# Four-head graph attention with residual add and layer normalization

A Trainium2 kernel in raw Bass, and a series of changes to it. Each change is traced through the code, then its result is given.

The kernel handles 4096 nodes as four chunks of 1024 output rows, each worked through in 32 groups: four heads times eight groups of four neighbour tiles. The sync engine loads adjacency half-rows, the vector engine turns them into fp8 in `convert`, the tensor engine transposes them into two PSUM buffers `tr` in `turn_words`, and `store_edges` on the scalar or vector queue writes them into one of two halves of `edges`, at groups fixed by `convert_at`, `turn_at` and `store_at`. For each group the scalar engine, joined by the vector engine in four groups of five, compares scores into `above`, the vector engine forms `imat` and, in two groups of three, `jmat`, and the tensor engine multiplies these masks (`edges` itself where there is no `jmat`) with exponentially weighted features held as three bf16 parts, accumulating in six PSUM banks seeded from `meanw`. `join` reads the banks of each head, and `finish` divides, adds the residual and normalizes. The engine queues are ordered against each other only by semaphore counts such as `group_summed`, `i_ready`, `words_turned`, `stored_act` and `stored_dve`.

## The reference

~~~python
import numpy as np
import jax
import jax.numpy as jnp
def _softmax(x, axis=-1):
    return jax.nn.softmax(x, axis=axis)
def _gelu(x):
    return jax.nn.gelu(x, approximate=True)
def _silu(x):
    return jax.nn.silu(x)
def _sigmoid(x):
    return jax.nn.sigmoid(x)
def _layernorm(x, axis=-1, eps=1e-05):
    m = jnp.mean(x, axis=axis, keepdims=True)
    v = jnp.var(x, axis=axis, keepdims=True)
    return (x - m) / jnp.sqrt(v + eps)
def _scatter_add(tgt, idx, src, axis=0):
    return tgt.at[idx].add(src)
def _segment_sum(src, seg, n):
    return jax.ops.segment_sum(src, seg, n)
kernel_name = 'mk_adj_resnorm_d1_adj_r2_04494c'
def setup_inputs(seed: int=0):
    np.random.seed(seed)
    _w = jnp.asarray
    def _rec_inputs():
        import jax
        import jax.numpy as jnp
        _gk = jax.random.key(seed)
        x = -0.001003 + 1 * jax.random.normal(jax.random.fold_in(_gk, 1), (4096, 128), jnp.float32)
        _a = jax.random.bernoulli(jax.random.fold_in(_gk, 2), 0.00390625, (4096, 4096))
        adj = _a.astype(jnp.int32)
        return (x, adj)
    x, adj = _rec_inputs()
    def _L0_gnn_setup():
        import jax, jax.numpy as jnp
        import numpy as np
        IN_FEATURES = 128
        OUT_FEATURES = 128
        N_HEADS = 4
        N_HIDDEN = OUT_FEATURES // N_HEADS
        N_NODES = 3072
        SLOPE = 0.01
        MASK_VAL = -9000000000000000.0
        key = jax.random.key(seed)
        k1, k2, k3, k4 = jax.random.split(key, 4)
        h = jax.random.normal(k1, (N_NODES, IN_FEATURES), dtype=jnp.float32)
        adj_mat = jax.random.randint(k2, (N_NODES, N_NODES), 0, 2, dtype=jnp.int32)
        W = jax.random.normal(k3, (IN_FEATURES, N_HIDDEN * N_HEADS), dtype=jnp.float32) * (1.414 * np.sqrt(2.0 / (IN_FEATURES + N_HIDDEN * N_HEADS)))
        a = jax.random.normal(k4, (N_HEADS, 2 * N_HIDDEN, 1), dtype=jnp.float32) * (1.414 * np.sqrt(2.0 / (2 * N_HIDDEN + 1)))
        return {'h': h, 'adj_mat': adj_mat, 'W': W, 'a': a}
    _L0_gnn_all = _L0_gnn_setup()
    _L0_gnn_in = {k: v for k, v in _L0_gnn_all.items() if k in ('W', 'a')}
    del _L0_gnn_all
    return {'x': x, 'adj': adj, 'L0_gnn_W': _L0_gnn_in['W'], 'L0_gnn_a': _L0_gnn_in['a']}
def reference(x, adj, L0_gnn_W, L0_gnn_a):
    import jax
    import jax.numpy as jnp
    def _L0_gnn_ref(h, adj_mat, W, a):
        import jax, jax.numpy as jnp
        import numpy as np
        IN_FEATURES = 128
        OUT_FEATURES = 128
        N_HEADS = 4
        N_HIDDEN = OUT_FEATURES // N_HEADS
        N_NODES = 3072
        SLOPE = 0.01
        MASK_VAL = -9000000000000000.0
        n_nodes = h.shape[0]
        ht = (h @ W).reshape(n_nodes, N_HEADS, N_HIDDEN).transpose(1, 0, 2)
        src = jnp.einsum('hnd,hd->hn', ht, a[:, :N_HIDDEN, 0])
        tgt = jnp.einsum('hnd,hd->hn', ht, a[:, N_HIDDEN:, 0])
        e = src[:, :, None] + tgt[:, None, :]
        e = jnp.where(e >= 0, e, SLOPE * e)
        e = jnp.where(adj_mat[None, :, :] > 0, e, MASK_VAL)
        attn = jax.nn.softmax(e, axis=-1)
        h_prime = jnp.einsum('hnm,hmd->hnd', attn, ht)
        return h_prime.transpose(1, 0, 2).reshape(n_nodes, OUT_FEATURES)
    x = _layernorm(x + _L0_gnn_ref(x, adj, L0_gnn_W, L0_gnn_a), axis=-1)
    return x
_drawn_inputs = setup_inputs
def setup_inputs(seed=0):
    import zlib
    import numpy as np
    out = dict(_drawn_inputs(seed))
    spreads = {}
    factors = {}
    for name, (base, spread) in spreads.items():
        noise = np.random.default_rng([zlib.crc32(name.encode()), seed]).standard_normal(out[name].shape)
        drawn = base * np.exp(spread * noise) if base else spread * noise
        out[name] = jnp.asarray(drawn.astype(out[name].dtype))
    for name, factor in factors.items():
        out[name] = (out[name] * factor).astype(out[name].dtype)
    return out
~~~

## The kernel

This version passes the check below.

~~~python
import concourse.bass as bass
from concourse import mybir
from contextlib import ExitStack
def graph_attention_residual_norm(
    nc: bass.Bass,
    x: bass.AP,
    adj: bass.AP,
    W: bass.AP,
    a: bass.AP,
    score_rows: bass.AP,
    out: bass.AP,
):
    fp32 = mybir.dt.float32
    bf16 = mybir.dt.bfloat16
    fp8 = mybir.dt.float8e4
    i32 = mybir.dt.int32
    u32 = mybir.dt.uint32
    u8 = mybir.dt.uint8
    ALU = mybir.AluOpType
    ACT = mybir.ActivationFunctionType
    AX = mybir.AxisListType
    N, F = x.shape
    H = a.shape[0]
    D = F // H
    K = D + 1
    PARTS = 3
    KP = PARTS * K
    P = 128
    R = 2
    B = N // (P * R)
    T = B * R
    GT = 4
    GB = GT // R
    G = T // GT
    CH = 1024
    NCH = N // CH
    NT = CH // P
    HB = B // 2
    HALF = N // 2
    STEPS = 2 * NT
    GROUPS = H * G
    ALLG = NCH * GROUPS
    ACC = 6
    PER = 2
    BANK = 512
    NB_ACC = NT // PER
    READS = NB_ACC // 2
    DVE_TILES = (1, 1, 1, 1, 0)
    BY_MATMUL = (0, 0, 1)
    ACT_STORES = tuple(range(0, STEPS, 2))
    CONVERT_FROM, CONVERT_SPAN = 0, GROUPS - 6
    TURN_LAG = 0
    CONVERT_FROM_0, CONVERT_SPAN_0 = 10, GROUPS - 11
    DVE_STORE_LAG, ACT_STORE_LAG = 4, 6
    JOIN_AT = 2
    FINISH_AT = (4, 6)
    X_AT = 10
    SROW_AFTER = 6
    FIRST_CONVERT = (0, 0, 1, 1, 2, 2, 3, 3)
    FIRST_TURN = (0, 0, 1, 1, 2, 2, 3, 3)
    FIRST_STORE = (2, 2, 3, 3, 4, 4, 5, 5)
    SPLIT_AT = (None, 1, 4, 7)
    SPLIT_DVE_LAG, SPLIT_ACT_LAGS = 2, (5, 7, 8)
    BIG = float(2 ** 60)
    TINY = float(2.0 ** -100)
    EPS = 1e-5
    CSLOTS, ISLOTS, JSLOTS = 4, 3, 3
    EDGE, I_SHIFT = -0.125, 5
    XSUMS = N // BANK
    HALF_STEPS = NT
    PROJ_CONVERT = {2: 1, 8: 2, 13: 3}
    PROJ_TURN = {4: 0, 9: 1, 14: 2}
    PROJ_STORE = {7: 0, 12: 1}
    EARLY = HALF_STEPS
    convert_at, turn_at, store_at = {}, {}, {}
    for k in range(EARLY, STEPS):
        i = k - EARLY
        convert_at.setdefault(FIRST_CONVERT[i], []).append(k)
        turn_at.setdefault(FIRST_TURN[i], []).append(k)
        store_at.setdefault(FIRST_STORE[i], []).append(k)
    for k in range(STEPS, NCH * STEPS):
        c, i = k // STEPS, k % STEPS
        start, span = (CONVERT_FROM_0, CONVERT_SPAN_0) if c == 1 else (CONVERT_FROM, CONVERT_SPAN)
        at = (c - 1) * GROUPS + start + i * span // (STEPS - 1)
        convert_at.setdefault(at, []).append(k)
        turn_at.setdefault(at + TURN_LAG, []).append(k)
        needed = c * GROUPS + (0 if i < HALF_STEPS else G // 2)
        by = (at + ACT_STORE_LAG, needed + 1) if i in ACT_STORES else (at + DVE_STORE_LAG, needed - 1)
        store_at.setdefault(min(by), []).append(k)
    def dve_tiles(g):
        return DVE_TILES[g % len(DVE_TILES)]
    def j_by_matmul(g):
        return bool(BY_MATMUL[g % len(BY_MATMUL)])
    def act_stores(k):
        return k < STEPS or k % STEPS in ACT_STORES
    def stores_before(k, by_act):
        return sum(act_stores(i) == by_act for i in range(k))
    act_before = [0]
    dve_before = [0]
    j_groups = [g for g in range(ALLG) if not j_by_matmul(g)]
    j_before = [0]
    for g in range(ALLG):
        act_before.append(act_before[-1] + GT - dve_tiles(g))
        dve_before.append(dve_before[-1] + dve_tiles(g))
        j_before.append(j_before[-1] + (not j_by_matmul(g)))
    def bank_of(s, j):
        return ((s % H) * NB_ACC + j) % ACC
    def reads_before(s, j):
        had = [(s0, j0) for s0 in range(s) for j0 in range(NB_ACC) if bank_of(s0, j0) == bank_of(s, j)]
        return had[-1][0] * READS + had[-1][1] // 2 + 1 if had else None
    ctx = ExitStack()
    with ctx:
        def sb(name, shape, dt):
            return ctx.enter_context(nc.sbuf_tensor(name, shape, dt))
        def pb(name, shape, dt):
            return ctx.enter_context(nc.psum_tensor(name, shape, dt))
        def sem(name):
            return ctx.enter_context(nc.semaphore(name))
        adj_rows = sb("adj_rows", [P, 2, HALF], i32)
        edge_rows = sb("edge_rows", [P, 2, HALF], fp8)
        edges = sb("edges", [P, 2, G, GB * CH * R], u8)
        above = sb("above", [P, CSLOTS, GB * CH * R], u8)
        ij = sb("ij", [P, ISLOTS + JSLOTS, GB * CH * R], u8)
        imat, jmat = ij[:, 0:ISLOTS, :], ij[:, ISLOTS:, :]
        weights = sb("weights", [P, T + 1, H, 2 * KP], bf16)
        srow = sb("srow", [P, 2, CH], fp32)
        heads = sb("heads", [P, NT, H, K], fp32)
        joined = sb("joined", [P, NT, 2, K], fp32)
        y = sb("y", [P, NT, F], fp32)
        rden = sb("rden", [P, NT, H], fp32)
        stats = sb("stats", [P, NT, 6], fp32)
        moments = sb("moments", [P, NT, 2], fp32)
        rstd = sb("rstd", [P, NT], fp32)
        power = sb("power", [P, NT], fp32)
        ident = sb("ident", [P, P], fp32)
        ident16 = sb("ident16", [P, P], bf16)
        ones = sb("ones", [P, P], bf16)
        onesf = sb("onesf", [H, P], fp32)
        wraw = sb("wraw", [P, F], fp32)
        avec = sb("avec", [P, H, 2, D], fp32)
        wprod = sb("wprod", [P, H, 2, D], fp32)
        wa = sb("wa", [P, 2, H], fp32)
        wx = sb("wx", [P, H * K + H], fp32)
        xsum = sb("xsum", [P, XSUMS], fp32)
        t = sb("t", [P, T, H], fp32)
        tneg = sb("tneg", [P, T, H], fp32)
        tbig = sb("tbig", [P, T, H], fp32)
        eA = sb("eA", [P, T, H], fp32)
        eB = sb("eB", [P, T, H], fp32)
        ab = sb("ab", [P, T, H, 2], fp32)
        tmax = sb("tmax", [P, H], fp32)
        tcol = sb("tcol", [H, 1], fp32)
        tdiag = sb("tdiag", [H, H], fp32)
        tall = sb("tall", [P, H], fp32)
        meanw = sb("meanw", [P, H, K], fp32)
        split = sb("split", [P, T * K], fp32)
        s_all = sb("s_all", [P, H, T], fp32)
        s_turned = sb("s_turned", [H * T, P], fp32)
        early = edges[:, 1, :, :].rearrange("p g c -> p (g c)").bitcast(fp32)
        WIDE = H * K + H
        features = early[:, 0:T * WIDE].rearrange("p (t c) -> p t c", t=T)
        h1 = features[:, :, 0:H * K].rearrange("p t (h k) -> p t h k", h=H)
        unsplit = [early[:, T * WIDE + i * T * K:T * WIDE + (i + 1) * T * K] for i in range(3)] + [split[:, :]]
        xq = above[:, :, :].rearrange("p s c -> p (s c)").bitcast(fp32)[:, 0:T * F].rearrange(
            "p (b r f) -> p b r f", b=B, r=R)
        xT = ij[:, :, :].rearrange("p s c -> p (s c)").bitcast(fp32)[:, 0:T * F]
        def split_a(h):
            return unsplit[h % 2].rearrange("p (t k) -> p t k", k=K)
        def split_b(h):
            return unsplit[2 + h % 2].rearrange("p (t k) -> p t k", k=K)
        def part_of(h, side, part):
            return weights[:, 0:T, h, side * KP + part * K:side * KP + (part + 1) * K]
        acc_all = pb("acc_all", [P, ACC, PER, BANK // PER], fp32)
        acc = acc_all[:, :, :, 0:2 * KP]
        tr = [pb(f"tr{i}", [P, 2 * BANK], bf16) for i in range(2)]
        def columns(i, j):
            first = (i // R) * CH * R + i % R
            if j is None:
                return slice(first, first + CH * R - R + 1, R)
            return slice(first + j * P * R, first + (j + 1) * P * R - R + 1, R)
        def start_bank(u):
            return acc_all[:, u % ACC, :, :].rearrange("p j c -> p (j c)")
        U_XT = 0
        U_PROJ = U_XT + N // BANK
        U_S = U_PROJ + T // 2
        U_MEAN = U_S + 1
        U_TMAX = U_MEAN + 1
        U_TALL = U_TMAX + 1
        U_ALL = U_TALL + 1
        VECTOR_READS = tuple(range(U_PROJ + 1, U_S, 2)) + (U_MEAN, U_TMAX, U_TALL)
        x_in = [sem(f"x_in{i}") for i in range(2)]
        w_in, a_in, y_in = sem("w_in"), sem("a_in"), sem("y_in")
        adj_in = [sem(f"adj_in{i}") for i in range(2)]
        srow_in = [sem(f"srow_in{i}") for i in range(2)]
        s_out, y_out = sem("s_out"), sem("y_out")
        ident_ready, consts_ready = sem("ident_ready"), sem("consts_ready")
        pool_chain = sem("pool_chain")
        dve_chain = sem("dve_chain")
        wx_ready = sem("wx_ready")
        start_filled = sem("start_filled")
        start_read_act = sem("start_read_act")
        start_read_dve = sem("start_read_dve")
        s_ready = sem("s_ready")
        tmax_ready, tdiag_ready = sem("tmax_ready"), sem("tdiag_ready")
        t_ready = sem("t_ready")
        exp_in, exp_done = sem("exp_in"), sem("exp_done")
        a_residual1, a_residual2 = sem("a_residual1"), sem("a_residual2")
        b_product = sem("b_product")
        b_residual1, b_residual2 = sem("b_residual1"), sem("b_residual2")
        b_high = sem("b_high")
        a_middle, b_middle = sem("a_middle"), sem("b_middle")
        a_split, b_split = sem("a_split"), sem("b_split")
        mean_split = sem("mean_split")
        rows_converted = sem("rows_converted")
        words_turned = sem("words_turned")
        stored_act, stored_dve = sem("stored_act"), sem("stored_dve")
        act_above, dve_above = sem("act_above"), sem("dve_above")
        i_ready, j_ready = sem("i_ready"), sem("j_ready")
        group_summed = sem("group_summed")
        sums_read = sem("sums_read")
        rden_ready, added = sem("rden_ready"), sem("added")
        moments_ready, rstd_ready, y_normed = sem("moments_ready"), sem("rstd_ready"), sem("y_normed")
        def store_place(k):
            c, n, half = k // STEPS, k % NT, k // NT % 2
            blocks = edges[:, c % 2, :, :].rearrange("p g (b x) -> p (g b) x", b=GB)
            return blocks[:, half * HB:(half + 1) * HB, n * P * R:(n + 1) * P * R]
        def start_was_read(eng, u):
            by_dve = sum(v <= u for v in VECTOR_READS)
            if u in VECTOR_READS:
                eng.wait_ge(start_read_dve, by_dve)
            else:
                eng.wait_ge(start_read_act, u + 1 - by_dve)
        def heads_are_split(eng):
            eng.wait_ge(exp_in, 2)
            eng.wait_ge(a_split, H)
            eng.wait_ge(b_split, H)
        def was_stored(eng, k):
            eng.wait_ge(stored_act if act_stores(k) else stored_dve, stores_before(k + 1, act_stores(k)))
        block = ctx.enter_context(nc.Block())
        x_tiles = x.rearrange("(b q r) f -> q b (r f)", q=P, r=R)
        x_rows = x.rearrange("(c b q r) f -> c q b r f", c=NCH, q=P, r=R)
        out_rows = out.rearrange("(c b q r) f -> c q b r f", c=NCH, q=P, r=R)
        y_rows = y[:, :, :].rearrange("p (b r) f -> p b r f", r=R)
        adj_tiles = adj.rearrange("(b q r) m -> b r q m", q=P, r=R)
        @block.sync
        def _(sp):
            for i in range(2):
                sp.dma_start(xq[:, i * HB:(i + 1) * HB, :, :].rearrange("p b r f -> p b (r f)"),
                             x_tiles[:, i * HB:(i + 1) * HB, :]).then_inc(x_in[i], 16)
            sp.dma_start(wraw[:, :], W).then_inc(w_in, 16)
            sp.dma_start(avec[:, :, :, :].rearrange("p h k d -> p (h k d)"),
                         a.rearrange("h e o -> (h e o)").partition_broadcast(P)).then_inc(a_in, 16)
            def load_adj(k):
                if k >= 2:
                    sp.wait_ge(rows_converted, k - 1)
                n, half = k // STEPS * NT + k % NT, k // NT % 2
                sp.dma_start(adj_rows[:, k % 2, :],
                             adj_tiles[n // R, n % R, :, half * HALF:(half + 1) * HALF]).then_inc(adj_in[k % 2], 16)
            def load_srow(s):
                c, h = s // H, s % H
                if s >= 2:
                    sp.wait_ge(act_above, act_before[(s - 1) * G])
                    sp.wait_ge(dve_above, dve_before[(s - 1) * G])
                sp.dma_start(srow[:, s % 2, :],
                             score_rows[h, c * CH:(c + 1) * CH].partition_broadcast(P)).then_inc(srow_in[s % 2], 16)
            for k in range(SROW_AFTER):
                load_adj(k)
            sp.wait_ge(s_out, 16)
            load_srow(0)
            load_srow(1)
            for k in range(SROW_AFTER, EARLY + 2):
                load_adj(k)
            sp.dma_start(y_rows, x_rows[0]).then_inc(y_in, 16)
            for g in range(ALLG):
                c, gc, s = g // GROUPS, g % GROUPS, g // G
                if g % G == 0 and s >= 1 and s + 1 < NCH * H:
                    load_srow(s + 1)
                for k in convert_at.get(g, ()):
                    if k + 2 < NCH * STEPS:
                        load_adj(k + 2)
                if gc == X_AT and c:
                    sp.wait_ge(y_normed, c)
                    sp.dma_start(out_rows[c - 1], y_rows).then_inc(y_out, 16)
                    sp.wait_ge(y_out, 16 * c)
                    sp.dma_start(y_rows, x_rows[c]).then_inc(y_in, 16)
            sp.wait_ge(y_normed, NCH)
            sp.dma_start(out_rows[NCH - 1], y_rows).then_inc(y_out, 16)
            sp.wait_ge(y_out, 16 * NCH)
        @block.gpsimd
        def _(pool):
            made = [0]
            def link(ins):
                made[0] += 1
                ins.then_inc(pool_chain, 1)
                pool.wait_ge(pool_chain, made[0])
            link(pool.memset(ident[:, :], 0.0))
            pool.affine_select(out=ident[:, :], in_=ident[:, :], compare_op=ALU.not_equal, fill=1.0,
                               base=0, pattern=[[-1, P]], channel_multiplier=1).then_inc(ident_ready, 1)
            pool.wait_ge(ident_ready, 1)
            link(pool.tensor_copy(ident16[:, :], ident[:, :]))
            link(pool.memset(ones[:, :], 1.0))
            link(pool.memset(power[:, :], -0.5))
            link(pool.memset(meanw[:, :, :], 0.0))
            pool.memset(onesf[:, :], 1.0).then_inc(consts_ready, 1)
            pool.wait_ge(exp_done, 2)
            link(pool.tensor_scalar(eB[:, :, :], eB[:, :, :], -1.0, 0.0, ALU.mult, ALU.add))
            for h in range(H):
                if h >= 2:
                    pool.wait_ge(b_split, h - 1)
                pool.tensor_tensor(split_b(h), h1[:, :, h, :],
                                   eB[:, :, h:h + 1].broadcast_to([P, T, K]), ALU.mult).then_inc(b_product, 1)
                for part in range(2):
                    pool.wait_ge((b_high, b_middle)[part], h + 1)
                    pool.tensor_tensor(split_b(h), split_b(h), part_of(h, 1, part),
                                       ALU.subtract).then_inc((b_residual1, b_residual2)[part], 1)
            for c in range(NCH):
                pool.wait_ge(moments_ready, c + 1)
                link(pool.tensor_scalar(rstd[:, :], moments[:, :, 1], 1.0, EPS, ALU.mult, ALU.add))
                pool.tensor_tensor(rstd[:, :], rstd[:, :], power[:, :], ALU.pow).then_inc(rstd_ready, 1)
        @block.scalar
        def _(act):
            def store_edges(k):
                act.wait_ge(words_turned, k + 1)
                c = k // STEPS
                if c == 1:
                    heads_are_split(act)
                if c >= 2:
                    act.wait_ge(group_summed, (c - 1) * GROUPS)
                act.copy(store_place(k).bitcast(fp32), tr[k % 2][:, :].bitcast(fp32).rearrange("p (b n) -> p b n", b=HB)
                         ).then_inc(stored_act, 1)
            for k in range(N // BANK):
                act.wait_ge(start_filled, U_XT + k + 1)
                nc.scalar.activation(xT[:, k * BANK:(k + 1) * BANK], start_bank(U_XT + k), ACT.Identity,
                                     accum_out=xsum[:, k:k + 1]).then_inc(start_read_act, 1)
            for p in range(T // 2):
                if p % 2 == 0:
                    act.wait_ge(start_filled, U_PROJ + p + 1)
                    act.copy(features[:, 2 * p:2 * p + 2, :].rearrange("p t c -> p (t c)"),
                             start_bank(U_PROJ + p)[:, 0:2 * WIDE]).then_inc(start_read_act, 1)
                if p in PROJ_STORE:
                    store_edges(PROJ_STORE[p])
            act.wait_ge(start_filled, U_S + 1)
            act.copy(s_turned[:, :], start_bank(U_S)[:, 0:P]).then_inc(start_read_act, 1)
            start_was_read(act, U_S)
            act.dma_start(score_rows.rearrange("h (t q) -> (h t) q", q=P), s_turned[:, :]).then_inc(s_out, 16)
            for k in range(len(PROJ_STORE), 4):
                store_edges(k)
            act.wait_ge(exp_in, 1)
            nc.scalar.activation(eA[:, :, :], eA[:, :, :], ACT.Exp).then_inc(exp_done, 1)
            nc.scalar.activation(eB[:, :, :], eB[:, :, :], ACT.Exp, scale=0.01).then_inc(exp_done, 1)
            act.wait_ge(exp_in, 2)
            nc.scalar.activation(ab[:, :, :, :], ab[:, :, :, :], ACT.Exp).then_inc(exp_done, 1)
            def split_head(h, part):
                act.wait_ge((b_product, b_residual1, b_residual2)[part], h + 1)
                act.copy(part_of(h, 1, part), split_b(h)).then_inc((b_high, b_middle, b_split)[part], 1)
                if part < PARTS - 1:
                    act.wait_ge((a_residual1, a_residual2)[part], h + 1)
                    act.copy(part_of(h, 0, part + 1), split_a(h)).then_inc((a_middle, a_split)[part], 1)
            store_edges(4)
            split_head(0, 0)
            store_edges(5)
            split_head(0, 1)
            store_edges(6)
            split_head(0, 2)
            store_edges(7)
            act.wait_ge(t_ready, 1)
            for g in range(ALLG):
                c, gc, h, b, s = g // GROUPS, g % GROUPS, g // G % H, g % G, g // G
                if b == 0:
                    act.wait_ge(srow_in[s % 2], 16 * (s // 2 + 1))
                if g >= CSLOTS:
                    act.wait_ge(i_ready, g - CSLOTS + 1)
                for i in range(GT - dve_tiles(g)):
                    nc.scalar.activation(above[:, g % CSLOTS, columns(i, None)], srow[:, s % 2, :], ACT.Sigmoid,
                                         bias=tbig[:, b * GT + i, h:h + 1], scale=BIG).then_inc(act_above, 1)
                for k in store_at.get(g, ()):
                    if act_stores(k):
                        store_edges(k)
                for hs in range(1, H):
                    for part in range(PARTS):
                        if g == SPLIT_AT[hs] + SPLIT_ACT_LAGS[part]:
                            split_head(hs, part)
        @block.vector
        def _(dve):
            made = [0]
            def link(ins):
                made[0] += 1
                ins.then_inc(dve_chain, 1)
                dve.wait_ge(dve_chain, made[0])
            def convert(k):
                dve.wait_ge(adj_in[k % 2], 16 * (k // 2 + 1))
                if k >= 2:
                    dve.wait_ge(words_turned, k - 1)
                nc.vector.tensor_scalar(edge_rows[:, k % 2, :], adj_rows[:, k % 2, :], 0.0, EDGE,
                                        ALU.is_gt, ALU.mult, saturate=False).then_inc(rows_converted, 1)
            def store_edges(k):
                dve.wait_ge(words_turned, k + 1)
                c = k // STEPS
                if c == 1:
                    heads_are_split(dve)
                if c >= 2:
                    dve.wait_ge(group_summed, (c - 1) * GROUPS)
                nc.vector.tensor_copy(store_place(k).bitcast(u32), tr[k % 2][:, :].bitcast(u32).rearrange("p (b n) -> p b n", b=HB)
                                      ).then_inc(stored_dve, 1)
            dve.wait_ge(w_in, 16)
            dve.wait_ge(a_in, 16)
            w3 = wraw[:, :].rearrange("p (h d) -> p h d", h=H)
            link(nc.vector.tensor_tensor(wprod[:, :, :, :], w3.unsqueeze(2).broadcast_to([P, H, 2, D]),
                                         avec[:, :, :, :], ALU.mult))
            link(nc.vector.tensor_reduce(wa[:, :, :].rearrange("p k h -> p h k"), wprod[:, :, :, :], AX.X, ALU.add))
            by_head = wx[:, 0:H * K].rearrange("p (h k) -> p h k", h=H)
            nc.vector.tensor_copy(by_head[:, :, 0:D], w3)
            nc.vector.tensor_copy(by_head[:, :, D], wa[:, 1, :])
            nc.vector.tensor_copy(wx[:, H * K:], wa[:, 0, :]).then_inc(wx_ready, 1)
            convert(0)
            for p in range(T // 2):
                if p % 2:
                    dve.wait_ge(start_filled, U_PROJ + p + 1)
                    nc.vector.tensor_copy(features[:, 2 * p:2 * p + 2, :].rearrange("p t c -> p (t c)"),
                                          start_bank(U_PROJ + p)[:, 0:2 * WIDE]).then_inc(start_read_dve, 1)
                if p in PROJ_CONVERT:
                    convert(PROJ_CONVERT[p])
            start_was_read(dve, U_S - 1)
            start_was_read(dve, U_S - 2)
            nc.vector.tensor_copy(s_all[:, :, :].rearrange("p h t -> p t h"),
                                  features[:, :, H * K:]).then_inc(s_ready, 1)
            link(nc.vector.tensor_copy(t[:, :, :], h1[:, :, :, D]))
            nc.vector.tensor_reduce(tmax[:, :], t[:, :, :].rearrange("p t h -> p h t"), AX.X,
                                    ALU.max).then_inc(tmax_ready, 1)
            nc.vector.memset(h1[:, :, :, D], 1.0)
            dve.wait_ge(consts_ready, 1)
            dve.wait_ge(start_filled, U_MEAN + 1)
            link(nc.vector.tensor_scalar(meanw[0:XSUMS, :, :].rearrange("p h k -> p (h k)"),
                                         start_bank(U_MEAN)[0:XSUMS, 0:H * K], TINY, None,
                                         ALU.mult))
            link(nc.vector.memset(meanw[0:XSUMS, :, D], TINY * (N // XSUMS)))
            dve.wait_ge(start_filled, U_TMAX + 1)
            link(nc.vector.tensor_reduce(tcol[:, :], start_bank(U_TMAX)[0:H, 0:P], AX.X, ALU.max))
            nc.vector.tensor_scalar(tdiag[:, :], ident[0:H, 0:H], tcol[:, :], None,
                                    ALU.mult).then_inc(tdiag_ready, 1)
            dve.sem_inc(start_read_dve, 2)
            nc.vector.tensor_scalar(tneg[:, :, :], t[:, :, :], -1.0, None, ALU.mult)
            nc.vector.tensor_scalar(tbig[:, :, :], t[:, :, :], BIG, None, ALU.mult).then_inc(t_ready, 1)
            both = weights[:, T, :, :].rearrange("p h (z c k) -> p h z c k", z=2, k=K)
            for part in range(PARTS):
                link(nc.vector.tensor_copy(both[:, :, :, part, :], meanw[:, :, :].unsqueeze(2).broadcast_to([P, H, 2, K])))
                if part < PARTS - 1:
                    link(nc.vector.tensor_tensor(meanw[:, :, :], meanw[:, :, :], both[:, :, 0, part, :], ALU.subtract))
            nc.vector.sem_inc(mean_split, 1)
            dve.wait_ge(start_filled, U_TALL + 1)
            nc.vector.tensor_copy(tall[:, :], start_bank(U_TALL)[:, 0:H]).then_inc(start_read_dve, 1)
            dve.wait_ge(start_read_dve, len(VECTOR_READS))
            for to in (eA, eB):
                last = nc.vector.tensor_tensor(to[:, :, :], t[:, :, :],
                                               tall[:, :].unsqueeze(1).broadcast_to([P, T, H]), ALU.subtract)
            last.then_inc(exp_in, 1)
            dve.wait_ge(start_filled, U_S + 1)
            s_th = s_all[:, :, :].rearrange("p h t -> p t h")
            link(nc.vector.tensor_tensor(s_th, s_th, tall[:, :].unsqueeze(1).broadcast_to([P, T, H]),
                                         ALU.add))
            nc.vector.tensor_scalar(ab[:, :, :, 0], s_th, 0.99, 0.0, ALU.mult, ALU.min)
            nc.vector.tensor_scalar(ab[:, :, :, 1], s_th, -0.99, 0.0, ALU.mult,
                                    ALU.min).then_inc(exp_in, 1)
            def compare(g):
                h, b, s = g // G % H, g % G, g // G
                n = dve_tiles(g)
                if n and b < 2:
                    dve.wait_ge(srow_in[s % 2], 16 * (s // 2 + 1))
                if n and g >= CSLOTS:
                    dve.wait_ge(i_ready, g - CSLOTS + 1)
                for i in range(GT - n, GT):
                    nc.vector.tensor_scalar(above[:, g % CSLOTS, columns(i, None)], srow[:, s % 2, :],
                                            tneg[:, b * GT + i, h:h + 1], None, ALU.is_ge).then_inc(dve_above, 1)
            def split_head(h, part):
                if part == 0:
                    if h >= 2:
                        dve.wait_ge(a_split, h - 1)
                    link(nc.vector.tensor_tensor(split_a(h), h1[:, :, h, :],
                                                 eA[:, :, h:h + 1].broadcast_to([P, T, K]), ALU.mult))
                    link(nc.vector.tensor_copy(part_of(h, 0, 0), split_a(h)))
                else:
                    dve.wait_ge(a_middle, h + 1)
                nc.vector.tensor_tensor(split_a(h), split_a(h), part_of(h, 0, part),
                                        ALU.subtract).then_inc((a_residual1, a_residual2)[part], 1)
            convert(4)
            dve.wait_ge(exp_done, 1)
            split_head(0, 0)
            convert(5)
            split_head(0, 1)
            convert(6)
            convert(7)
            def make_i(g):
                c, b = g // GROUPS, g % G
                dve.wait_ge(act_above, act_before[g + 1])
                dve.wait_ge(dve_above, dve_before[g + 1])
                if g % GROUPS in (0, G // 2):
                    steps = STEPS * c + (HALF_STEPS if g % GROUPS == 0 else STEPS)
                    dve.wait_ge(stored_act, stores_before(steps, True))
                    if stores_before(steps, False):
                        dve.wait_ge(stored_dve, stores_before(steps, False))
                if g == 0:
                    dve.wait_ge(start_filled, U_ALL)
                if g >= ISLOTS:
                    dve.wait_ge(group_summed, g - ISLOTS + 1)
                nc.vector.scalar_tensor_tensor(imat[:, g % ISLOTS, :].bitcast(u32),
                                               above[:, g % CSLOTS, :].bitcast(u32), I_SHIFT,
                                               edges[:, c % 2, b, :].bitcast(u32), ALU.logical_shift_left,
                                               ALU.bitwise_and).then_inc(i_ready, 1)
            def make_j(g):
                c, b = g // GROUPS, g % G
                n = j_before[g]
                dve.wait_ge(i_ready, g + 1)
                if n >= JSLOTS:
                    dve.wait_ge(group_summed, j_groups[n - JSLOTS] + 1)
                nc.vector.tensor_tensor(jmat[:, n % JSLOTS, :].bitcast(u32), imat[:, g % ISLOTS, :].bitcast(u32),
                                        edges[:, c % 2, b, :].bitcast(u32), ALU.bitwise_xor).then_inc(j_ready, 1)
            def join(s):
                c, h = s // H, s % H
                dve.wait_ge(group_summed, (s + 1) * G)
                for i in range(READS):
                    first = bank_of(s, 2 * i)
                    view = acc[:, first:first + 2, :, :].rearrange("p b j (z c k) -> p (b j) z k c", z=2, k=K)
                    nc.vector.tensor_reduce(joined[:, i * NT // READS:(i + 1) * NT // READS, :, :], view, AX.X,
                                            ALU.add).then_inc(sums_read, 1)
                dve.wait_ge(sums_read, (s + 1) * READS)
                if s == 0:
                    dve.wait_ge(exp_done, 3)
                rows = ab[:, c * NT:(c + 1) * NT, h, :]
                link(nc.vector.tensor_tensor(joined[:, :, :, :], joined[:, :, :, :],
                                             rows.unsqueeze(3).broadcast_to([P, NT, 2, K]), ALU.mult))
                link(nc.vector.tensor_tensor(heads[:, :, h, :], joined[:, :, 0, :], joined[:, :, 1, :], ALU.add))
            def finish(c, part):
                if part == 0:
                    link(nc.vector.reciprocal(rden[:, :, :], heads[:, :, :, D]))
                    link(nc.vector.tensor_tensor(heads[:, :, :, 0:D], heads[:, :, :, 0:D],
                                                 rden[:, :, :].unsqueeze(3).broadcast_to([P, NT, H, D]), ALU.mult))
                    dve.wait_ge(y_in, 16 * (c + 1))
                    y4 = y[:, :, :].rearrange("p j (h d) -> p j h d", h=H)
                    link(nc.vector.tensor_tensor(y4, y4, heads[:, :, :, 0:D], ALU.add))
                    for j in range(NT):
                        last = nc.vector.bn_stats(stats[:, j, :], y[:, j, :])
                    link(last)
                    for j in range(NT):
                        last = nc.vector.bn_aggr(moments[:, j, :], stats[:, j, :])
                    last.then_inc(moments_ready, 1)
                else:
                    dve.wait_ge(rstd_ready, c + 1)
                    for j in range(NT):
                        last = nc.vector.tensor_scalar(y[:, j, :], y[:, j, :], moments[:, j, 0:1], rstd[:, j:j + 1],
                                                       ALU.subtract, ALU.mult)
                    last.then_inc(y_normed, 1)
            compare(0)
            for g in range(ALLG):
                c, gc, b, s = g // GROUPS, g % GROUPS, g % G, g // G
                if g + 1 < ALLG:
                    compare(g + 1)
                make_i(g)
                for k in store_at.get(g, ()):
                    if not act_stores(k):
                        store_edges(k)
                for k in convert_at.get(g, ()):
                    convert(k)
                for hs in range(1, H):
                    for part in range(PARTS - 1):
                        if g == SPLIT_AT[hs] + part * SPLIT_DVE_LAG:
                            split_head(hs, part)
                if b == JOIN_AT and s:
                    join(s - 1)
                if not j_by_matmul(g):
                    make_j(g)
                if c and gc in FINISH_AT:
                    finish(c - 1, FINISH_AT.index(gc))
            join(NCH * H - 1)
            finish(NCH - 1, 0)
            finish(NCH - 1, 1)
        @block.tensor
        def _(pe):
            def turn_words(k):
                pe.wait_ge(rows_converted, k + 1)
                if k >= 2:
                    was_stored(pe, k - 2)
                for b in range(HB):
                    last = nc.tensor.transpose(tr[k % 2][:, b * P:(b + 1) * P],
                                               edge_rows[:, k % 2, b * P * R:(b + 1) * P * R].bitcast(bf16),
                                               ident16[:, :])
                last.then_inc(words_turned, 1)
            def free_bank(u):
                if u >= ACC:
                    start_was_read(pe, u - ACC)
                return start_bank(u)
            pe.wait_ge(ident_ready, 1)
            for k in range(N // BANK):
                pe.wait_ge(x_in[2 * k // (N // BANK)], 16)
                to = free_bank(U_XT + k)
                for i in range(GT):
                    last = nc.tensor.transpose(to[:, i * P:(i + 1) * P], xq[:, k * GB + i // R, i % R, :], ident[:, :])
                last.then_inc(start_filled, 1)
            pe.wait_ge(wx_ready, 1)
            pe.wait_ge(consts_ready, 1)
            for p in range(T // 2):
                if p in PROJ_TURN:
                    turn_words(PROJ_TURN[p])
                to = free_bank(U_PROJ + p)
                start_was_read(pe, U_XT + p // 2)
                for z in range(2):
                    k = 2 * p + z
                    last = nc.tensor.matmul(to[:, z * WIDE:(z + 1) * WIDE], xT[:, k * P:(k + 1) * P], wx[:, :],
                                            start=True, stop=True)
                last.then_inc(start_filled, 1)
            to = free_bank(U_S)
            pe.wait_ge(s_ready, 1)
            nc.tensor.transpose(to[:, 0:P], s_all[:, :, :].rearrange("p h t -> p (h t)"),
                                ident[:, :]).then_inc(start_filled, 1)
            nc.tensor.matmul(free_bank(U_MEAN)[0:XSUMS, 0:H * K], xsum[:, :],
                             wx[:, 0:H * K], start=True, stop=True).then_inc(start_filled, 1)
            to = free_bank(U_TMAX)
            pe.wait_ge(tmax_ready, 1)
            nc.tensor.transpose(to[0:H, 0:P], tmax[:, :], ident[:, :]).then_inc(start_filled, 1)
            to = free_bank(U_TALL)
            pe.wait_ge(tdiag_ready, 1)
            nc.tensor.matmul(to[:, 0:H], onesf[:, :], tdiag[:, :], start=True, stop=True).then_inc(start_filled, 1)
            for k in range(len(PROJ_TURN), EARLY):
                turn_words(k)
            for u in range(U_ALL - ACC, U_ALL):
                start_was_read(pe, u)
            for g in range(ALLG):
                c, gc, h, b, s = g // GROUPS, g % GROUPS, g // G % H, g % G, g // G
                for k in turn_at.get(g, ()):
                    turn_words(k)
                if b == 0 and c == 0:
                    if h == 0:
                        pe.wait_ge(mean_split, 1)
                    pe.wait_ge(a_split, h + 1)
                    pe.wait_ge(b_split, h + 1)
                pe.wait_ge(i_ready, g + 1)
                if not j_by_matmul(g):
                    pe.wait_ge(j_ready, j_before[g + 1])
                for j in range(NT):
                    bank = bank_of(s, j // PER)
                    if b == 0 and j % PER == 0:
                        had = reads_before(s, j // PER)
                        if had:
                            pe.wait_ge(sums_read, had)
                        nc.tensor.matmul(acc[:, bank, :, :], ones[:, :],
                                         weights[:, T, h, :].unsqueeze(1).broadcast_to([P, PER, 2 * KP]),
                                         start=True, stop=False, skip_group_check=True)
                    to = acc[:, bank, j % PER, :]
                    for i in range(GT):
                        k = b * GT + i
                        cols = columns(i, j)
                        i_m = imat[:, g % ISLOTS, cols].bitcast(fp8)
                        if j_by_matmul(g):
                            nc.tensor.matmul(to, i_m, weights[:, k, h, :], start=False, stop=False,
                                             skip_group_check=True)
                            j_m = edges[:, c % 2, b, cols].bitcast(fp8)
                        else:
                            nc.tensor.matmul(to[:, 0:KP], i_m, weights[:, k, h, 0:KP], start=False, stop=False,
                                             skip_group_check=True)
                            j_m = jmat[:, j_before[g] % JSLOTS, cols].bitcast(fp8)
                        last = nc.tensor.matmul(to[:, KP:2 * KP], j_m, weights[:, k, h, KP:2 * KP], start=False,
                                                stop=(b == G - 1 and i == GT - 1), skip_group_check=True)
                last.then_inc(group_summed, 1)
def kernel(x, adj, L0_gnn_W, L0_gnn_a):
    import numpy as np
    import concourse.bacc as bacc
    from concourse.bass_utils import run_bass_kernel_spmd
    nc = bacc.Bacc("TRN2", target_bir_lowering=False, num_devices=1)
    arrays = {"x": x, "adj": adj, "W": L0_gnn_W, "a": L0_gnn_a}
    arrays = {name: np.ascontiguousarray(value) for name, value in arrays.items()}
    args = [nc.dram_tensor(name, v.shape, mybir.dt.from_np(v.dtype), kind="ExternalInput").ap()
            for name, v in arrays.items()]
    heads = arrays["a"].shape[0]
    rows, features = arrays["x"].shape
    score_rows = nc.dram_tensor("score_rows", (heads, rows), mybir.dt.float32, kind="Internal").ap()
    out = nc.dram_tensor("out", (rows, features), mybir.dt.float32, kind="ExternalOutput").ap()
    graph_attention_residual_norm(nc, *args, score_rows, out)
    r = run_bass_kernel_spmd(nc, [arrays], core_ids=[0])
    return r.results[0]["out"]
~~~

## The check

Each version is built for the chip and then run in the instruction-level simulator with its race detector on. The run must end, and the outputs must be finite and agree with the reference within bounds. A version can fail by a data race (a PSUM bank conflict among them), a semaphore race, a deadlock, NaN or inf, wrong values, a read of memory that it has not written, or a refusal by the build. The simulator fills memory that was never written with NaN and refuses most reads of bytes that still belong to an earlier tile.

## Change 1, to the kernel above

This one passes the check and is taken as given; some later changes start from it.

~~~diff
--- before.py
+++ after.py
@@ -84,9 +84,7 @@
         at = (c - 1) * GROUPS + start + i * span // (STEPS - 1)
         convert_at.setdefault(at, []).append(k)
         turn_at.setdefault(at + TURN_LAG, []).append(k)
-        needed = c * GROUPS + (0 if i < HALF_STEPS else G // 2)
-        by = (at + ACT_STORE_LAG, needed + 1) if i in ACT_STORES else (at + DVE_STORE_LAG, needed - 1)
-        store_at.setdefault(min(by), []).append(k)
+        store_at.setdefault(at + (ACT_STORE_LAG if i in ACT_STORES else DVE_STORE_LAG), []).append(k)
     def dve_tiles(g):
         return DVE_TILES[g % len(DVE_TILES)]
     def j_by_matmul(g):
~~~

## Change 2, on top of change 1

~~~diff
--- before.py
+++ after.py
@@ -49,8 +49,7 @@
     BY_MATMUL = (0, 0, 1)
     ACT_STORES = tuple(range(0, STEPS, 2))
     CONVERT_FROM, CONVERT_SPAN = 0, GROUPS - 6
-    TURN_LAG = 0
-    CONVERT_FROM_0, CONVERT_SPAN_0 = 10, GROUPS - 11
+    CONVERT_FROM_0, CONVERT_SPAN_0 = 10, GROUPS - 10
     DVE_STORE_LAG, ACT_STORE_LAG = 4, 6
     JOIN_AT = 2
     FINISH_AT = (4, 6)
@@ -83,7 +82,7 @@
         start, span = (CONVERT_FROM_0, CONVERT_SPAN_0) if c == 1 else (CONVERT_FROM, CONVERT_SPAN)
         at = (c - 1) * GROUPS + start + i * span // (STEPS - 1)
         convert_at.setdefault(at, []).append(k)
-        turn_at.setdefault(at + TURN_LAG, []).append(k)
+        turn_at.setdefault(at + 1, []).append(k)
         store_at.setdefault(at + (ACT_STORE_LAG if i in ACT_STORES else DVE_STORE_LAG), []).append(k)
     def dve_tiles(g):
         return DVE_TILES[g % len(DVE_TILES)]
@@ -152,12 +151,12 @@
         tall = sb("tall", [P, H], fp32)
         meanw = sb("meanw", [P, H, K], fp32)
         split = sb("split", [P, T * K], fp32)
-        s_all = sb("s_all", [P, H, T], fp32)
         s_turned = sb("s_turned", [H * T, P], fp32)
         early = edges[:, 1, :, :].rearrange("p g c -> p (g c)").bitcast(fp32)
         WIDE = H * K + H
         features = early[:, 0:T * WIDE].rearrange("p (t c) -> p t c", t=T)
         h1 = features[:, :, 0:H * K].rearrange("p t (h k) -> p t h k", h=H)
+        s_rows = features[:, :, H * K:]
         unsplit = [early[:, T * WIDE + i * T * K:T * WIDE + (i + 1) * T * K] for i in range(3)] + [split[:, :]]
         xq = above[:, :, :].rearrange("p s c -> p (s c)").bitcast(fp32)[:, 0:T * F].rearrange(
             "p (b r f) -> p b r f", b=B, r=R)
@@ -198,7 +197,6 @@
         start_filled = sem("start_filled")
         start_read_act = sem("start_read_act")
         start_read_dve = sem("start_read_dve")
-        s_ready = sem("s_ready")
         tmax_ready, tdiag_ready = sem("tmax_ready"), sem("tdiag_ready")
         t_ready = sem("t_ready")
         exp_in, exp_done = sem("exp_in"), sem("exp_done")
@@ -420,8 +418,6 @@
                     convert(PROJ_CONVERT[p])
             start_was_read(dve, U_S - 1)
             start_was_read(dve, U_S - 2)
-            nc.vector.tensor_copy(s_all[:, :, :].rearrange("p h t -> p t h"),
-                                  features[:, :, H * K:]).then_inc(s_ready, 1)
             link(nc.vector.tensor_copy(t[:, :, :], h1[:, :, :, D]))
             nc.vector.tensor_reduce(tmax[:, :], t[:, :, :].rearrange("p t h -> p h t"), AX.X,
                                     ALU.max).then_inc(tmax_ready, 1)
@@ -453,11 +449,10 @@
                                                tall[:, :].unsqueeze(1).broadcast_to([P, T, H]), ALU.subtract)
             last.then_inc(exp_in, 1)
             dve.wait_ge(start_filled, U_S + 1)
-            s_th = s_all[:, :, :].rearrange("p h t -> p t h")
-            link(nc.vector.tensor_tensor(s_th, s_th, tall[:, :].unsqueeze(1).broadcast_to([P, T, H]),
+            link(nc.vector.tensor_tensor(s_rows, s_rows, tall[:, :].unsqueeze(1).broadcast_to([P, T, H]),
                                          ALU.add))
-            nc.vector.tensor_scalar(ab[:, :, :, 0], s_th, 0.99, 0.0, ALU.mult, ALU.min)
-            nc.vector.tensor_scalar(ab[:, :, :, 1], s_th, -0.99, 0.0, ALU.mult,
+            nc.vector.tensor_scalar(ab[:, :, :, 0], s_rows, 0.99, 0.0, ALU.mult, ALU.min)
+            nc.vector.tensor_scalar(ab[:, :, :, 1], s_rows, -0.99, 0.0, ALU.mult,
                                     ALU.min).then_inc(exp_in, 1)
             def compare(g):
                 h, b, s = g // G % H, g % G, g // G
@@ -605,9 +600,9 @@
                     last = nc.tensor.matmul(to[:, z * WIDE:(z + 1) * WIDE], xT[:, k * P:(k + 1) * P], wx[:, :],
                                             start=True, stop=True)
                 last.then_inc(start_filled, 1)
-            to = free_bank(U_S)
-            pe.wait_ge(s_ready, 1)
-            nc.tensor.transpose(to[:, 0:P], s_all[:, :, :].rearrange("p h t -> p (h t)"),
+            start_was_read(pe, U_S - 2)
+            start_was_read(pe, U_S - 1)
+            nc.tensor.transpose(free_bank(U_S)[:, 0:P], s_rows.rearrange("p t h -> p h t"),
                                 ident[:, :]).then_inc(start_filled, 1)
             nc.tensor.matmul(free_bank(U_MEAN)[0:XSUMS, 0:H * K], xsum[:, :],
                              wx[:, 0:H * K], start=True, stop=True).then_inc(start_filled, 1)
~~~

The change widens `CONVERT_SPAN_0` by one, turns words one group after conversion, and replaces `s_all` and `s_ready` with the view `s_rows` of `features`. Two things are to be checked: whether the tensor engine's transpose reads `s_rows` after both features copies and before the in-place add, and whether every `store_edges` on the vector queue precedes the `make_i` whose `stored_dve` wait counts it.

`start_was_read(pe, U_S - 2)` waits for `start_read_act` 16 and `start_was_read(pe, U_S - 1)` for `start_read_dve` 8, which cover all sixteen projection copies. The in-place add follows `dve.wait_ge(start_filled, U_S + 1)`, a count that the transpose itself raises. The read is ordered on both sides.

Step 31 converts at group 10 + 22 = 32 and is stored at 36. `make_i(36)` waits for `stored_dve` 8, with seven vector stores issued ahead of it and the eighth behind it in the same group. That is a circle, but only a run can meet it.

The Trainium skill, "TensorE: Matmul & The Clock Gate", gives a transpose as `in.T @ identity`, so `s_rows.rearrange("p t h -> p h t")` is the stationary operand. It may have one free dimension, its M columns. Here h has step 1 and count 4, and t has step `WIDE` = 136 and count 32. They would merge only if h stepped 136 * 32 = 4352. The build refuses this `nc.tensor.transpose` while the tensor block is being written, before any semaphore is waited on.

Verdict: the build refuses it.

Result: the version was refused by the build.

~~~text
AssertionError: matmul: the stationary operand (lhsT) lowers to [[16384, 128], [1, 4], [136, 32]], which must be a [K, M] pattern with exactly one free dimension (got 3 dims including the partition dim); slice or rearrange lhsT so its free dims merge (the compiler back end: "RHS AP can only have one free dimension")
  line 669, in kernel: graph_attention_residual_norm(nc, *args, score_rows, out)
  line 569, in graph_attention_residual_norm: @block.tensor
  line 605, in _: nc.tensor.transpose(free_bank(U_S)[:, 0:P], s_rows.rearrange("p t h -> p h t"),
~~~

## Change 3, to the kernel above

~~~diff
--- before.py
+++ after.py
@@ -50,7 +50,7 @@
     ACT_STORES = tuple(range(0, STEPS, 2))
     CONVERT_FROM, CONVERT_SPAN = 0, GROUPS - 6
     TURN_LAG = 0
-    CONVERT_FROM_0, CONVERT_SPAN_0 = 10, GROUPS - 11
+    CONVERT_FROM_0, CONVERT_SPAN_0 = 10, GROUPS - 10
     DVE_STORE_LAG, ACT_STORE_LAG = 4, 6
     JOIN_AT = 2
     FINISH_AT = (4, 6)
~~~

The change raises `CONVERT_SPAN_0` from `GROUPS - 11` to `GROUPS - 10`, spreading the converts and turns of the second chunk over one more group. Two things are to be checked: whether each `turn_words` gets its `was_stored` count from stores that need no group still queued behind it, and whether the chunk's last `store_edges` precedes the `make_i` that waits for it.

Chunk 1 now uses 10 + i * 22 // 15. Odd steps lie three groups apart, so from step 19 on an odd turn at tensor group p awaits a vector store in group p + 1, whose `make_i` needs `group_summed` p - 1. Even steps put the awaited store at scalar group p + 4 or earlier, needing `make_i(p)` and `group_summed` p - 2. Each turn has p groups ahead of it.

At group 32 steps 31 and 32 meet. `turn_words(31)` awaits store 29 in vector group 33, issued before `convert(33)`, which awaits that turn. Both stand before `join(3)` in group 34, whose `sums_read` 7 tensor group 32's matmuls need, and the turn precedes those matmuls. `turn_words(32)` awaits store 30 in scalar group 36, which needs `make_i(32)` and `turn_words(30)` at tensor group 30. No circle forms.

Step 31's store is at min(32 + 4, 36 - 1) = 35. `make_i(35)` ahead of it needs `group_summed` 33, groups 0 to 32, all ahead of `turn_words(33)`, which awaits this store. It is issued before `make_i(36)`, which waits for `stored_dve` 8; store 30 supplies `stored_act` 24. The last stores arrive in time.

Verdict: it passes the check.

Result: the version passed the check.

## Change 4, on top of change 1

~~~diff
--- before.py
+++ after.py
@@ -49,8 +49,7 @@
     BY_MATMUL = (0, 0, 1)
     ACT_STORES = tuple(range(0, STEPS, 2))
     CONVERT_FROM, CONVERT_SPAN = 0, GROUPS - 6
-    TURN_LAG = 0
-    CONVERT_FROM_0, CONVERT_SPAN_0 = 10, GROUPS - 11
+    CONVERT_FROM_0, CONVERT_SPAN_0 = 10, GROUPS - 10
     DVE_STORE_LAG, ACT_STORE_LAG = 4, 6
     JOIN_AT = 2
     FINISH_AT = (4, 6)
@@ -83,7 +82,7 @@
         start, span = (CONVERT_FROM_0, CONVERT_SPAN_0) if c == 1 else (CONVERT_FROM, CONVERT_SPAN)
         at = (c - 1) * GROUPS + start + i * span // (STEPS - 1)
         convert_at.setdefault(at, []).append(k)
-        turn_at.setdefault(at + TURN_LAG, []).append(k)
+        turn_at.setdefault(at + 1, []).append(k)
         store_at.setdefault(at + (ACT_STORE_LAG if i in ACT_STORES else DVE_STORE_LAG), []).append(k)
     def dve_tiles(g):
         return DVE_TILES[g % len(DVE_TILES)]
@@ -152,12 +151,12 @@
         tall = sb("tall", [P, H], fp32)
         meanw = sb("meanw", [P, H, K], fp32)
         split = sb("split", [P, T * K], fp32)
-        s_all = sb("s_all", [P, H, T], fp32)
         s_turned = sb("s_turned", [H * T, P], fp32)
         early = edges[:, 1, :, :].rearrange("p g c -> p (g c)").bitcast(fp32)
         WIDE = H * K + H
         features = early[:, 0:T * WIDE].rearrange("p (t c) -> p t c", t=T)
         h1 = features[:, :, 0:H * K].rearrange("p t (h k) -> p t h k", h=H)
+        s_rows = features[:, :, H * K:]
         unsplit = [early[:, T * WIDE + i * T * K:T * WIDE + (i + 1) * T * K] for i in range(3)] + [split[:, :]]
         xq = above[:, :, :].rearrange("p s c -> p (s c)").bitcast(fp32)[:, 0:T * F].rearrange(
             "p (b r f) -> p b r f", b=B, r=R)
@@ -420,8 +419,6 @@
                     convert(PROJ_CONVERT[p])
             start_was_read(dve, U_S - 1)
             start_was_read(dve, U_S - 2)
-            nc.vector.tensor_copy(s_all[:, :, :].rearrange("p h t -> p t h"),
-                                  features[:, :, H * K:]).then_inc(s_ready, 1)
             link(nc.vector.tensor_copy(t[:, :, :], h1[:, :, :, D]))
             nc.vector.tensor_reduce(tmax[:, :], t[:, :, :].rearrange("p t h -> p h t"), AX.X,
                                     ALU.max).then_inc(tmax_ready, 1)
@@ -453,11 +450,10 @@
                                                tall[:, :].unsqueeze(1).broadcast_to([P, T, H]), ALU.subtract)
             last.then_inc(exp_in, 1)
             dve.wait_ge(start_filled, U_S + 1)
-            s_th = s_all[:, :, :].rearrange("p h t -> p t h")
-            link(nc.vector.tensor_tensor(s_th, s_th, tall[:, :].unsqueeze(1).broadcast_to([P, T, H]),
+            link(nc.vector.tensor_tensor(s_rows, s_rows, tall[:, :].unsqueeze(1).broadcast_to([P, T, H]),
                                          ALU.add))
-            nc.vector.tensor_scalar(ab[:, :, :, 0], s_th, 0.99, 0.0, ALU.mult, ALU.min)
-            nc.vector.tensor_scalar(ab[:, :, :, 1], s_th, -0.99, 0.0, ALU.mult,
+            nc.vector.tensor_scalar(ab[:, :, :, 0], s_rows, 0.99, 0.0, ALU.mult, ALU.min)
+            nc.vector.tensor_scalar(ab[:, :, :, 1], s_rows, -0.99, 0.0, ALU.mult,
                                     ALU.min).then_inc(exp_in, 1)
             def compare(g):
                 h, b, s = g // G % H, g % G, g // G
@@ -605,9 +601,9 @@
                     last = nc.tensor.matmul(to[:, z * WIDE:(z + 1) * WIDE], xT[:, k * P:(k + 1) * P], wx[:, :],
                                             start=True, stop=True)
                 last.then_inc(start_filled, 1)
-            to = free_bank(U_S)
-            pe.wait_ge(s_ready, 1)
-            nc.tensor.transpose(to[:, 0:P], s_all[:, :, :].rearrange("p h t -> p (h t)"),
+            start_was_read(pe, U_S - 2)
+            start_was_read(pe, U_S - 1)
+            nc.tensor.transpose(free_bank(U_S)[:, 0:P], s_rows.rearrange("p t h -> p h t"),
                                 ident[:, :]).then_inc(start_filled, 1)
             nc.tensor.matmul(free_bank(U_MEAN)[0:XSUMS, 0:H * K], xsum[:, :],
                              wx[:, 0:H * K], start=True, stop=True).then_inc(start_filled, 1)
~~~

The change lengthens `CONVERT_SPAN_0` by one group, delays each later `turn_words` by one group, and reads scores through `s_rows` instead of `s_all`, leaving `s_ready` declared but unused. Two things are to be checked: whether the chunk's last vector `store_edges` is issued before the `make_i` waiting on its `stored_dve` count, and whether `s_rows` stays intact in `edges` until its last reader finishes.

Step 31 converts at group 10 + 22 = 32, and `store_at` holds its vector store at 32 + 4 = 36. `make_i(36)` waits for `stored_dve` 8; stores 17 to 29 give seven, and the eighth is issued after it. The turn lag closes another circle: `turn_words(31)` stands behind tensor group 32, which needs `sums_read` 7 from `join(3)` in vector group 34, behind `convert(33)`, which awaits that turn. Both faults need a run.

`s_rows` is columns 132 to 135 of `features`, inside `edges[:, 1]`. Chunk 1's stores there pass `heads_are_split`, which waits for `exp_in` 2, raised by the write of `ab[:, :, :, 1]`, its last reader. `s_rows` stays intact.

The transpose takes its data as the stationary operand: the Trainium skill, "TensorE: Matmul & The Clock Gate", writes it `in.T @ identity`. That operand may have one free dimension. `s_rows.rearrange("p t h -> p h t")` has two, h with step 1 and count 4, t with step 136 and count 32, and 1 is not 136 * 32, so they cannot merge. The build refuses the instruction before anything runs.

Verdict: the build refuses it.

Result: the version was refused by the build.

~~~text
AssertionError: matmul: the stationary operand (lhsT) lowers to [[16384, 128], [1, 4], [136, 32]], which must be a [K, M] pattern with exactly one free dimension (got 3 dims including the partition dim); slice or rearrange lhsT so its free dims merge (the compiler back end: "RHS AP can only have one free dimension")
  line 670, in kernel: graph_attention_residual_norm(nc, *args, score_rows, out)
  line 570, in graph_attention_residual_norm: @block.tensor
  line 606, in _: nc.tensor.transpose(free_bank(U_S)[:, 0:P], s_rows.rearrange("p t h -> p h t"),
~~~
